# A change to a kernel

A Trainium2 kernel in raw Bass. Each change is traced through the code before it is run; then its result is given, and at the end why.

## The inputs

From the reference program:

~~~python
kernel_name = 'mk_pixart_resid_d1_seqx_r8_8ba66b'
~~~

The reference program's inputs, by name, type and shape:

~~~text
x: float32 [128, 64, 128]
cond_1024: float32 [128, 128]
ctx_1024: float32 [128, 64, 128]
L0_xcond_attn1_wq: float32 [128, 1024]
L0_xcond_attn1_wk: float32 [128, 1024]
L0_xcond_attn1_wv: float32 [128, 1024]
L0_xcond_attn1_wo: float32 [1024, 128]
L0_xcond_attn1_bo: float32 [128]
L0_xcond_attn2_wq: float32 [128, 1024]
L0_xcond_attn2_wk: float32 [128, 1024]
L0_xcond_attn2_wv: float32 [128, 1024]
L0_xcond_attn2_wo: float32 [1024, 128]
L0_xcond_attn2_bo: float32 [128]
L0_xcond_ff_w1: float32 [128, 1024]
L0_xcond_ff_b1: float32 [1024]
L0_xcond_ff_w2: float32 [512, 128]
L0_xcond_ff_b2: float32 [128]
L0_xcond_norm1_w: float32 [128, 256]
L0_xcond_norm1_b: float32 [256]
L0_xcond_norm2_w: float32 [128, 256]
L0_xcond_norm2_b: float32 [256]
L0_xcond_norm3_w: float32 [128, 256]
L0_xcond_norm3_b: float32 [256]
L0_ffn_wqkv: float32 [24, 128]
L0_ffn_w1: float32 [8, 704, 128]
L0_ffn_w2: float32 [8, 128, 352]
~~~

## The kernel

This version passes the check below. Parts that the changes do not touch are left out, as marked.

~~~python
from contextlib import ExitStack
from itertools import count
import concourse.bass as bass
from concourse import mybir
F32 = mybir.dt.float32
F32R = mybir.dt.float32r
U32 = mybir.dt.uint32
ALU = mybir.AluOpType
ACT = mybir.ActivationFunctionType
AX_X = mybir.AxisListType.X
P = 128
EPS = 1e-5
def pixart_block_moe(nc, t_in, out):
    x_d, cond_d, ctx_d = t_in["x"], t_in["cond_1024"], t_in["ctx_1024"]
    B, S, D = x_d.shape
# ... lines 16 to 22 left out
    E, F2, _ = t_in["L0_ffn_w1"].shape
    F = F2 // 2
    CT = 512
    NT = CT // P
    NC = B * S // CT
# ... lines 28 to 40 left out
    NG = len(GROUPS)
# ... lines 42 to 49 left out
    rows_s = nc.dram_tensor("rows_s", [OFF[1] + E * REG[1] + P, RW], F32).ap()
# ... lines 51 to 53 left out
    with ctx:
        def sem(name):
            return ctx.enter_context(nc.semaphore(name))
        def sb(name, shape, dt=F32, where=ctx):
            return where.enter_context(nc.sbuf_tensor(name, shape, dt))
# ... lines 59 to 61 left out
        tri = sb("tri", [P, P])
        allone = sb("allone", [P, P])
        pri = sb("pri", [P, E])
        base = sb("base", [P, NG, E])
# ... lines 66 to 72 left out
        ms = sb("ms", [P, NT, E])
        mc = sb("mc", [P, NT, E])
        tot = sb("tot", [P, E])
        cnt = sb("cnt", [P, E])
# ... lines 77 to 82 left out
        rpos = sb("rpos", [P, NT, E])
# ... lines 84 to 167 left out
        psum = [ctx.enter_context(nc.psum_tensor(f"ps{i}", [P, CT], F32)) for i in range(8)]
        psS, psM, psT, psO = psum[0:2], psum[2], psum[4], psum[7]
        pstw = [psum[5:7], psum[2:4]]
        psH = psum[3]
        RINGS = ([*psum[5:7], psT, psH, *psS], [*psum[5:7], psT, psH, *psS], [*psum[5:7], psT, psH], [*psum[5:7], psH])
# ... lines 173 to 184 left out
        s_done, max_done, sub_done, exp_done = sem("s_done"), sem("max_done"), sem("sub_done"), sem("exp_done")
        sum_done, rec_done, prob_done = sem("sum_done"), sem("rec_done"), sem("prob_done")
        T_done, pt_done = sem("T_done"), sem("pt_done")
# ... lines 188 to 192 left out
        y1_done, y2_done, u_done, x1_done = sem("y1_done"), sem("y2_done"), sem("u_done"), sem("x1_done")
# ... lines 194 to 203 left out
        ff_done, gel, glu, glu_hi, glu_lo = sem("ff_done"), sem("gel"), sem("glu"), sem("glu_hi"), sem("glu_lo")
        f2_done, f2_out = sem("f2_done"), sem("f2_out")
# ... lines 206 to 210 left out
        made, rk, rx = sem("made"), sem("rk"), sem("rx")
        rt_ge, rt_idx, rt_gate, rt_id = sem("rt_ge"), sem("rt_idx"), sem("rt_gate"), sem("rt_id")
        rw_cp, pl_done, pl_out = sem("rw_cp"), sem("pl_done"), sem("pl_out")
# ... lines 214 to 220 left out
        ut_pe, ut_cp, y_pe, y_cp = sem("ut_pe"), sem("ut_cp"), sem("y_pe"), sem("y_cp")
# ... lines 222 to 227 left out
        def mm3(ps, w, m, first=True, last=True, add=False):
            for n, (i, j) in enumerate([(1, 0), (0, 1), (0, 0)]):
                mm = nc.tensor.matmul(ps, w(i), m(j), start=(first and n == 0), stop=(last and n == 2))
# ... lines 231 to 233 left out
        SR = [psum[i] for i in range(4)]
# ... lines 235 to 252 left out
        def tiles_at(i, u, h):
            return [n for n, at in enumerate(places) if isinstance(i, int) and at == (i, u, h)]
        def tiles_before(*at):
            return sum(p < at for p in places)
# ... lines 257 to 261 left out
        def ok(c):
            return not isinstance(c, int) or 0 <= c < NC
        def first(c):
            return isinstance(c, int) and c == 0
        def c_last(c):
            return isinstance(c, int) and c == NC - 1
        def live(i, u):
            return ok(i) if u < 2 else ok(i - 1)
        def before(i, u):
            return (i, u - 1) if u else (i - 1, 3)
        def after(i, u):
            return (i, u + 1) if u < 3 else (i + 1, 0)
        def seq(i, u):
            if first(i):
                return u
            if isinstance(i, int) and i == NC:
                return 4 * NC - 4 + u
            return 4 * i - 2 + u
        def rounds(engine, body):
            for i in range(4):
                body(i)
            with engine.Fori(4, NC - 1) as i:
                body(i)
            for i in range(NC - 1, NC + 3):
                body(i)
        def k_count(i, u, h):
            return HG * seq(i, u) + h + 1
        EARLY = 2
        def t_count(i, u, p):
            return 8 * seq(i, u) + 2 * p + 2
        def t_free(i, u, p):
            return [(tt_done, t_count(i, u, p))]
# ... lines 294 to 300 stand in the diff
        for n in (3 * E, E * E, E, E, E):
            parts.append(oT[:, room:room + NT * n].rearrange("p (t n) -> p t n", t=NT))
            room += NT * n
        assert room <= CT
        mixed, qk4, rt_max, rt_sum, rt_dot = parts
        qk4 = qk4.rearrange("p t (a b) -> p t a b", a=E)
        tmp2 = tmp[:].rearrange("p t d -> p (t d)")
        def tmp_free(i, u):
            if u == 0 and ok(i - 3):
                return [(glu_lo, FT * (i - 2))]
            if u == 1 and ok(i - 3):
                return [(st_x1, 16 * (i - 2)), (nrm[3], i - 2)]
            if u == 2 and ok(i - 2):
                return [(st_u, 16 * (i - 1))]
            if u == 3 and ok(i - 2):
                return [(glu_lo, FT * (i - 2) + 1)]
            return []
        HH = HG // 2
        def tt_tile(p, s):
            return tt[:, :, p * P + 64 * s:p * P + 64 * s + 64]
        def head_at(m):
            return HH * (m % 2) + m // 2
        def by_head(bank):
            return bank[:].rearrange("p (m q) -> p m q", m=HG)
        @block.sync
        def _(sp):
            for a in range(2):
                for k, n in enumerate(("wq", "wk", "wv")):
                    sp.dma_start(raw[a][k][:], t_in[f"L0_xcond_attn{a + 1}_{n}"]).then_inc(ld_w[a], 16)
# ... lines 330 to 332 left out
            for n in range(3):
                sp.dma_start(rawn[:, n, :], t_in[f"L0_xcond_norm{n + 1}_w"]).then_inc(ld_m, 16)
                sp.dma_start(brow[:, n, :], t_in[f"L0_xcond_norm{n + 1}_b"].unsqueeze(0)).then_inc(ld_m, 16)
            sp.dma_start(raw1[:], t_in["L0_xcond_ff_w1"]).then_inc(ld_m, 16)
            sp.dma_start(raw2[:], t_in["L0_xcond_ff_w2"].rearrange("(t p) n -> p t n", p=P)).then_inc(ld_m, 16)
            for a in range(2):
                sp.dma_start(b_o[:, a:a + 1], t_in[f"L0_xcond_attn{a + 1}_bo"].unsqueeze(1)).then_inc(ld_b, 16)
            sp.dma_start(b_1[:], t_in["L0_xcond_ff_b1"].rearrange("(t p) -> p t", p=P), allow_slow_non_contiguous=True).then_inc(ld_b, 16)
            sp.dma_start(b_2[:], t_in["L0_xcond_ff_b2"].unsqueeze(1)).then_inc(ld_b, 16)
# ... lines 342 to 366 left out
            def load_tile(n, reg):
# ... lines 368 to 370 left out
                at = sp.snap(reg, donate=True, min_val=0, max_val=rows_s.shape[0] - P)
                return rows_s[bass.ds(at, P), :]
# ... lines 373 to 392 left out
            def round_(i):
# ... lines 394 to 417 left out
                elif ok(i - 1):
# ... lines 419 to 430 left out
                elif ok(i):
                    load_mod(i, 1)
                if ok(i - 1):
                    if not first(i - 1):
                        sp.wait_ge(t_done, 8 * (seq(i - 1, 3) + 1))
# ... lines 436 to 442 left out
                if ok(i):
                    sp.wait_ge(y1_done, i + 1)
# ... lines 445 to 511 left out
        def _(pe):
            pe.wait_ge(consts, 3)
            pe.wait_ge(identity, 2)
            for n, tile in enumerate(tiles):
# ... lines 516 to 523 left out
                elif tile[0] in "MV":
# ... lines 525 to 532 left out
                elif tile[0] == "R":
                    pe.wait_ge(ld_m, 160)
                    mm = nc.tensor.transpose(ps[:, 0:3 * E], rawr[:], ident[0:3 * E, 0:3 * E])
                elif tile[0] == "C":
# ... lines 537 to 542 left out
            def wait(w):
                pe.wait_ge(*w)
# ... lines 545 to 554 left out
            def scores(i, u, p):
                n = 4 * seq(i, u) + p
# ... lines 557 to 560 left out
                if not (isinstance(n, int) and n < 2):
                    pe.wait_ge(sub_done, n - 1)
# ... lines 563 to 569 left out
            def turn(i, u, p):
                n = 4 * seq(i, u) + p
                if not (isinstance(n, int) and n < 1):
                    pe.wait_ge(pt_done, n)
                pe.wait_ge(prob_done, n + 1)
                for k in range(4):
                    mm = nc.tensor.transpose(psT[:, k * P:(k + 1) * P], pr[:, p, k * P:(k + 1) * P], ident[:])
                mm.then_inc(T_done, 1)
            def weigh(i, u, p):
                n = 4 * seq(i, u) + p
# ... lines 580 to 584 left out
                pe.wait_ge(pt_done, n + 1)
                if p >= 2:
                    for w in t_free(i, u, p - 2):
                        wait(w)
# ... lines 589 to 603 left out
                if h == HG - 1:
                    mm.then_inc(o_done, 1)
            def turn4(bank, done, src):
                for k in range(4):
                    mm = nc.tensor.transpose(bank[:, k * P:(k + 1) * P], src(k), ident[:])
                mm.then_inc(done, 1)
            def back(c, ready, done):
                pe.wait_ge(ready, c + 1)
                turn4(psM, done, lambda k: oT[:, k * P:(k + 1) * P])
            def ln_turn(c, k):
                pe.wait_ge(*((nrm[3], c + 1) if k == 3 else (mods[k], 2 * c + 2)))
                turn4(psM, hx[k], lambda t: rows[:, 0, t, 0:D] if k == 3 else (h1 if k == 0 else htm)[:, t, :])
            def glu_up(c, f):
                n = FT * c + f
                if not (isinstance(n, int) and n < 1):
                    pe.wait_ge(glu, n)
                if c_last(c) and f == 0:
                    other = max(m for m in range(tiles_before(*glu_from)) if pair(m) == 1)
                    pe.wait_ge(sil_done, other + 1)
                    pe.wait_ge(u_done2, other + 1)
                for bank, col in ((psS[0], f * P), (psS[1], DFF + f * P)):
                    mm = mm3(bank[:], lambda k: W1[:, k, col:col + P], lambda k: h3[:, k, :])
                mm.then_inc(ff_done, 1)
            def glu_down(c, f):
                pe.wait_ge(glu_lo, FT * c + f + 1)
                mm3(psM[:], lambda k: W2[:, k, f, :], lambda k: gl[:, k, :], first=f == 0, last=f == FT - 1).then_inc(f2_done, 1)
            def router(c):
                for t in range(NT):
# ... lines 632 to 646 stand in the diff
                    pe.wait_ge(eu_act, m - 1)
                return psS[m % 2]
            def expert_turn(e):
                r = e % RAWS
                if e == 0:
                    pe.wait_ge(sub_done, 4 * seq(NC - 1, 3) + 4)
                    pe.wait_ge(glu, FT * (NC - 2))
                pe.wait_ge(ld_e[r], 48 * (e // RAWS + 1))
                bank = expert_bank(e, 0)
                for j in range(4):
                    mm = nc.tensor.transpose(bank[:, j * P:(j + 1) * P], raw_1[:, r, j, :], ident[:])
                mm.then_inc(eu_pe, 1)
                bank = expert_bank(e, 1)
                nc.tensor.transpose(bank[:, 0:P], raw_1[:, r, 4, :], ident[:])
                nc.tensor.transpose(bank[:, P:P + 64], raw_1[0:64, r, 5, :], ident[0:64, 0:64])
                mm = nc.tensor.transpose(bank[:, P + 64:2 * P + 64], raw_2[:, r, 0:P], ident[:])
                mm.then_inc(eu_pe, 1)
                bank = expert_bank(e, 2)
                nc.tensor.transpose(bank[:, 0:P], raw_2[:, r, P:2 * P], ident[:])
                mm = nc.tensor.transpose(bank[0:F - 2 * P, P:2 * P], raw_2[:, r, 2 * P:F], ident[:])
                mm.then_inc(eu_pe, 1)
            WEf = WE[:].rearrange("p e f -> p (e f)")
            bA, bG, bX, bU, bY = (psum[3], psum[0]), (psum[4], psum[1]), psum[5], psum[6], psum[7]
            kept = [pe.alloc_register(f"kept{r}") for r in range(2)]
            def expert(reg):
                return pe.snap(reg, donate=True, min_val=0, max_val=(E - 1) * WS)
            def turn_x(n, r, nth):
                pe.wait_ge(xl[r], 16 * nth)
# ... lines 675 to 677 left out
            def up(n, r, v):
                pe.wait_ge(xt_cp, n + 1)
                used = pair_user(n) if isinstance(n, int) else n - 2
                if isinstance(n, int) and n < EARLY_TILES and pair(n) == 1 and places[n] > glu_to and places[used] < glu_from:
                    pe.wait_ge(glu, FT * NC)
# ... lines 683 to 718 left out
                regs, vs, earlier = opened
                n = n0 + k
                up(n, r, vs[k])
                if nth_next is not None:
                    turn_x(n + 1, (r + 1) % TB, nth_next)
                if not (first(n0) and k < 1):
                    turn_u(n - 1, (r - 1) % TB)
                if not (first(n0) and k < 2):
                    down(n - 2, (r - 2) % TB, vs[k - 2] if k >= 2 else earlier[k])
            def tiles_pe(n0, d, last=False):
                opened = open_tiles(n0, TB)
                for k in range(TB):
                    tile_pe(opened, n0, k, k, None if last and k == TB - 1 else d + 1 + (k + 1) // TB)
                if last:
                    turn_u(TILES - 1, TB - 1)
                    for k in (2, 1):
                        down(TILES - k, TB - k, opened[1][TB - k])
                close_tiles(opened)
            def first_tile():
                pe.wait_ge(tb_done, 1)
                pe.wait_ge(w_pad, 2)
                pe.wait_ge(eu_act, 3 * E)
                pe.wait_ge(o_out[1], NC)
                turn_x(0, 0, 1)
            def slot(i, u):
                here, last, then = live(i, u), live(*before(i, u)), live(*after(i, u))
                li, lu = before(i, u)
                for p in range(NT):
# ... lines 747 to 752 stand in the diff
                    if p >= 1 and last:
                        if p == 2:
                            for w in misc_free(li, lu):
                                wait(w)
                        weigh(li, lu, p - 1)
                    if here:
                        if p == 0 and u == 3 and ok(i - 2):
                            pe.wait_ge(glu, FT * (i - 2) + 1)
                        if p == 0 and u == 0 and ok(i - 3):
                            pe.wait_ge(glu, FT * (i - 2))
                        scores(i, u, p)
                    if p == 0 and u == 0 and ok(i - 3):
                        glu_down(i - 3, FT - 1)
                def next_key(h):
                    if h < len(RINGS[u]):
                        bank = RINGS[u][h]
                        if last:
                            for w in [(pt_done, 4 * seq(li, lu) + 4)] if bank is psT else [] if bank in psS else t_free(li, lu, 3 if bank is psH else 2):
                                wait(w)
                        if here and bank in psS:
                            pe.wait_ge(sub_done, 4 * seq(i, u) + 4)
                    keys(*after(i, u), h)
                if last:
                    weigh(li, lu, 3)
                def misc(lag, stage, evacuated=None):
                    if ok(i - lag):
                        if last and evacuated is None:
                            for w in t_free(li, lu, 3):
                                wait(w)
                        for w in misc_free(i, u)[:evacuated] if evacuated else misc_free(li, lu):
                            wait(w)
                        stage(i - lag)
                def turn_context(c):
                    pe.wait_ge(ld_c, 16 * (c + 1))
                    turn4(psM, cx, lambda k: c_in[:, k, :])
                def fill(i, u, h):
                    for n in tiles_at(i, u, h):
                        if n == 0:
                            first_tile()
                        n0 = tiles_before(i, u, 0)
                        if n == n0:
                            opened_now.append(open_tiles(n0, tiles_before(*after(i, u), 0) - n0))
# ... lines 795 to 802 stand in the diff
                    if last:
                        pe.wait_ge(pt_done, 4 * seq(li, lu) + 4)
                    turn4(psT, back1, lambda k: oT[:, k * P:(k + 1) * P])
                for h in range(HG):
# ... lines 807 to 813 stand in the diff
                            pe.wait_ge(o_out[0], i + 1)
                            if last:
                                pe.wait_ge(pt_done, 4 * seq(li, lu) + 4)
                            turn4(psT, back1, lambda k: oT[:, k * P:(k + 1) * P])
                    for k, (at, lag, name, _) in enumerate(stages):
# ... lines 819 to 825 stand in the diff
                    if last and h >= 2:
                        project(li, lu, h - 2)
                    if isinstance(i, int) and (i, u) == (NC, 0):
                        expert_turn(h)
                    if u == 2 and h == 3 and ok(i - 2):
                        if here:
                            pe.wait_ge(sub_done, 4 * seq(i, u) + 4)
# ... lines 833 to 841 stand in the diff
                    project(li, lu, HG - 1)
                fill(i, u, HG)
                if isinstance(i, int) and opened_now:
                    close_tiles(opened_now.pop())
            pe.wait_ge(mods[0], 2)
            turn4(psM, hx[0], lambda t: h1[:, t, :])
            for h in range(HG):
                keys(0, 0, h)
            rounds(pe, lambda i: [slot(i, u) for u in range(4)])
            tiles_pe(EARLY_TILES, EARLY_TILES // TB)
            with pe.Fori(EARLY_TILES // TB + 1, START[1]) as d:
                tiles_pe(TB * d, d)
            pe.wait_ge(tb_done, 2)
            with pe.Fori(START[1], START[2] - 1) as d:
                tiles_pe(TB * d, d)
            tiles_pe(TILES - TB, START[2] - 1, last=True)
        @block.scalar
        def _(act):
            def copy(o, i):
                return nc.scalar.activation(o, i, ACT.Copy)
            for n, tile in enumerate(tiles):
                ps = SR[n % 4]
                act.wait_ge(su_pe, n + 1)
                if tile[0] == "T":
                    _, a, k, g = tile
                    op = copy(wT[a][k][:, 4 * g:4 * g + 2, :].rearrange("p a b -> p (a b)"), ps[:, 0:2 * P])
                elif tile[0] == "M":
                    _, a, g = tile
                    op = copy(Mw[a][:, 0, 8 * (g // 2) + g % 2:8 * (g // 2) + 8:2, :], ps[:].rearrange("p (a b) -> p a b", a=4))
                elif tile[0] == "V":
                    _, a, g = tile
                    op = copy(Vw[a][:, 8 * (g // 2) + g % 2:8 * (g // 2) + 4:2, :], ps[:, 0:2 * P].rearrange("p (a b) -> p a b", a=2))
                elif tile[0] == "R":
                    op = copy(WR[:, 0, :], ps[:, 0:3 * E])
                elif tile[0] == "C":
# ... lines 877 to 884 left out
            def exp(i, u, p):
                act.wait_ge(sub_done, 4 * seq(i, u) + p + 1)
                nc.scalar.activation(pr[:, p, :], pr[:, p, :], ACT.Exp, scale=SCALE).then_inc(exp_done, 1)
            def turn_hi(i, u, p):
                n = 4 * seq(i, u) + p
# ... lines 890 to 892 left out
                copy(pt[:, p % 2, :], psT[:]).then_inc(pt_done, 1)
            def weigh_hi(i, u, p):
                n = 4 * seq(i, u) + p
                if p == 0 and not (isinstance(n, int) and n < 1):
                    act.wait_ge(o_done, seq(i, u))
                pst = pstw[p % 2]
                for s in range(2):
                    act.wait_ge(t_done, 2 * n + 1 + s)
                    copy(tt_tile(p, s), by_head(pst[s])).then_inc(tt_done, 1)
# ... lines 902 to 904 left out
            def out_attn(c, a):
                act.wait_ge(o_done, seq(c + 1 if a else c, 2 * a + 1) + 1)
# ... lines 907 to 916 left out
            def ln_hi(c, k):
# ... lines 918 to 920 left out
                if k < 2:
                    copy(hf[k][:], psM[:]).then_inc(hx_hi[k], 1)
                if k != 1:
                    copy((hk if k == 0 else h3)[:, 0, :], psM[:]).then_inc(hx_hi[k], 1)
# ... lines 925 to 933 left out
            def glu_split(c, f):
                n = FT * c + f
                act.wait_ge(glu, n + 1)
# ... lines 937 to 939 left out
            def out_glu(c):
# ... lines 941 to 946 left out
                nc.scalar.activation(oT[:], psM[:], ACT.Identity, bias=b_2[:, 0:1]).then_inc(f2_out, 1)
            def mix_out(c):
                act.wait_ge(rm_done, c + 1)
                copy(oT[:, 0:NT * 3 * E], psM[:, 0:NT * 3 * E]).then_inc(mix_cp, 1)
# ... lines 951 to 956 left out
            def gate_exp(c):
# ... lines 958 to 965 left out
            def tm_split(c):
                act.wait_ge(mods[0], 2 * c + 2)
                if not first(c):
                    act.wait_ge(t_done, 8 * (seq(c - 1, 1) + 1))
                copy(h_tm[:], h1[:]).then_inc(tm_done, 1)
            def context(c):
                act.wait_ge(cx, c + 1)
                copy(cT[:, 0, :], psM[:]).then_inc(cx_hi, 1)
            bA, bX, bY = (psum[3], psum[0]), psum[5], psum[7]
# ... lines 975 to 984 left out
            def weigh_y(n, r, nth):
                act.wait_ge(y_pe, n + 1)
                if not first(nth):
                    act.wait_ge(st_yo[r], 16 * nth)
                nc.scalar.activation(yo[:, r, :], bY[:, 0:D], ACT.Copy, scale=xr[:, r, D:D + 1]).then_inc(y_cp, 1)
            def step_act(n, r, nth, last=False):
                if not last:
                    copy_x(n + 1, r + 1)
                silu(n, r)
                if not (isinstance(n, int) and n < 2):
                    weigh_y(n - 2, (r - 2) % TB, nth)
            def fill(i, u, h):
                for n in tiles_at(i, u, h):
                    if n == 0:
                        copy_x(0, 0)
                    step_act(n, n % TB, (n - 2) // TB)
            def tiles_act(d, last=False):
                for r in range(TB):
                    step_act(TB * d + r, r, d if r >= 2 else d - 1, last and r == TB - 1)
            def slot(i, u):
                here, last, then = live(i, u), live(*before(i, u)), live(*after(i, u))
                li, lu = before(i, u)
                for p in range(NT):
                    if last:
                        turn_hi(li, lu, p)
                    if u == 0 and p == 0 and ok(i - 3):
                        out_glu(i - 3)
                    if p >= 1 and here:
# ... lines 1013 to 1027 stand in the diff
                            stage(i - lag)
                    if u == 3 and ok(i - 2):
                        if h in (2, 4, 6):
                            glu_act(i - 2, h // 2)
                        if h in (3, 5, 7):
                            glu_split(i - 2, h // 2)
                    if h < HG and then:
                        keys_hi(*after(i, u), h)
                    if isinstance(i, int) and (i, u) == (NC, 0) and h < HG:
                        expert_copy(h)
                    if h < HG:
                        fill(i, u, h)
                if last and lu == 1:
                    out_attn(li, 0)
                if last and lu == 3:
                    out_attn(li - 1, 1)
                fill(i, u, HG)
            ln_hi(0, 0)
            for h in range(HG):
                keys_hi(0, 0, h)
            rounds(act, lambda i: [slot(i, u) for u in range(4)])
            tiles_act(EARLY_TILES // TB)
            with act.Fori(EARLY_TILES // TB + 1, START[2] - 1) as d:
                tiles_act(d)
            tiles_act(START[2] - 1, last=True)
            weigh_y(TILES - 2, TB - 2, START[2] - 1)
            weigh_y(TILES - 1, TB - 1, START[2] - 1)
        @block.vector
        def _(dve):
# ... lines 1057 to 1060 left out
            for n, tile in enumerate(tiles):
# ... lines 1062 to 1066 left out
                elif tile[0] == "V":
                    _, a, g = tile
                    op = nc.vector.tensor_copy(Vw[a][:, 8 * (g // 2) + 4 + g % 2:8 * (g // 2) + 8:2, :], ps[:, 2 * P:].rearrange("p (a b) -> p a b", a=2))
                elif tile[0] == "M":
# ... lines 1071 to 1073 left out
                elif tile[0] == "R":
                    op = tensor(WR[:, 1, :], ps[:, 0:3 * E], f32(WR[:, 0, :]), ALU.subtract)
                elif tile[0] == "C":
                    op = nc.vector.tensor_copy(condT[:, B // 2:], ps[:, B // 2:B])
                else:
                    op = nc.vector.tensor_scalar(emb[:, tile[1], 0:D], ps[:, 0:D], 1.0, None, ALU.add)
# ... lines 1080 to 1086 left out
            def peak(i, u, p):
                n = 4 * seq(i, u) + p
# ... lines 1089 to 1091 left out
                tensor(heads(pr[:, p, :]), heads(psS[p % 2][:]), mx[:, p % 2, :].unsqueeze(2).broadcast_to([P, HG, 64]), ALU.subtract).then_inc(sub_done, 1)
            def total(i, u, p):
                n = 4 * seq(i, u) + p
                dve.wait_ge(exp_done, n + 1)
                nc.vector.tensor_reduce(sm[:, p, :], heads(pr[:, p, :]), AX_X, ALU.add).then_inc(sum_done, 1)
                dve.wait_ge(sum_done, n + 1)
                nc.vector.reciprocal(sm[:, p, :], sm[:, p, :]).then_inc(rec_done, 1)
            def ln_stats(k, c, src):
# ... lines 1100 to 1104 left out
                tensor(v[:, 0, :], me, mo, ALU.add).then_inc(stat[k], 1)
                tensor(v[:, 1, :], me, mo, ALU.subtract).then_inc(stat[k], 1)
                tensor(v[:, 2, :], M2e, M2o, ALU.add).then_inc(stat[k], 1)
# ... lines 1108 to 1111 left out
                tensor(v[:, 0, :], v[:, 2, :], v[:, 3, :], ALU.add).then_inc(stat[k], 1)
                dve.wait_ge(stat[k], z + 10)
                nc.vector.tensor_scalar(v[:, 5, :], v[:, 0, :], 1.0 / D, None, ALU.mult).then_inc(stat[k], 1)
                nc.vector.tensor_scalar(v[:, 6, :], v[:, 0, :], 1.0 / D, EPS, ALU.mult, ALU.add).then_inc(stat[k], 1)
# ... lines 1116 to 1123 left out
            def ln1(c):
# ... lines 1125 to 1135 left out
                tensor(h1[:], h1[:], mod[:, :, D:2 * D], ALU.add).then_inc(mods[0], 1)
            def ln_lo(c, k):
                dve.wait_ge(hx_hi[k], 2 * c + 2 if k == 0 else c + 1)
                dst = hk if k == 0 else h3
                tensor(dst[:, 1, :], psM[:], f32(dst[:, 0, :]), ALU.subtract).then_inc(hx_lo[k], 1)
            tiles3 = lambda ap: ap.rearrange("p (t d) -> p t d", t=NT)
            def after_attn1(c):
                dve.wait_ge(back1, c + 1)
                dve.wait_ge(ld_xn, 16 * c + 16)
                tensor(res[:], tiles3(psT[:]), res[:], ALU.add).then_inc(y1_done, 1)
            def norm2(c):
# ... lines 1147 to 1149 left out
                elif c == 1:
                    dve.wait_ge(hx[1], 1)
                ln_norm(1, res, htm)
            def after_attn2(c):
# ... lines 1154 to 1157 left out
                tensor(tmp[:], tiles3(psM[:]), res[:], ALU.add).then_inc(y2_done, 1)
# ... lines 1159 to 1165 left out
            def after_glu(c):
# ... lines 1167 to 1170 left out
                tensor(tmp[:], tiles3(psM[:]), res[:], ALU.add).then_inc(x1_done, 1)
# ... lines 1172 to 1179 left out
            def glu_mul(c, f):
                dve.wait_ge(gel, FT * c + f + 1)
                nc.vector.scalar_tensor_tensor(tmp2, psS[0][:], b_1[:, f:f + 1], tmp2, ALU.add, ALU.mult).then_inc(glu, 1)
# ... lines 1183 to 1185 left out
            def context(c):
                dve.wait_ge(cx_hi, c + 1)
                tensor(cT[:, 1, :], psM[:], f32(cT[:, 0, :]), ALU.subtract).then_inc(cx_lo, 1)
# ... lines 1189 to 1191 left out
            def router_sum(c):
                dve.wait_ge(rt_exp, c + 1)
                nc.vector.tensor_reduce(rt_sum, qk4, AX_X, ALU.add).then_inc(rt_tot, 1)
            def router_dot(c):
                dve.wait_ge(rt_mul, c + 1)
                nc.vector.tensor_reduce(rt_dot, qk4, AX_X, ALU.add).then_inc(rt_dotted, 1)
                dve.wait_ge(rt_tot, c + 1)
                nc.vector.reciprocal(rt_sum, rt_sum).then_inc(rt_rec, 1)
            PTE = [P, NT, E]
            def over(ap):
                return ap.unsqueeze(2).broadcast_to(PTE)
            def rstep(c, n, op):
                op.then_inc(rk, 1)
                dve.wait_ge(rk, RS * c + n)
            def pick(c, n, logits, k):
                rstep(c, n, nc.vector.tensor_reduce(rtop[:, k, :], logits, AX_X, ALU.max))
                rstep(c, n + 1, tensor(req[:], logits, over(rtop[:, k, :]), ALU.is_equal))
                rstep(c, n + 2, tensor(req[:], req[:], pri[:].unsqueeze(1).broadcast_to(PTE), ALU.mult))
                rstep(c, n + 3, nc.vector.tensor_reduce(rfe[:], req[:], AX_X, ALU.max))
                rstep(c, n + 4, tensor(mk[:, k], req[:], over(rfe[:]), ALU.is_equal))
            def top_first(c):
                dve.wait_ge(rt_done, c + 1)
                pick(c, 1, rt_o[:], 0)
            def top_second(c):
                rstep(c, 6, nc.vector.scalar_tensor_tensor(rl[:], mk[:, 0], -3e38, rt_o[:], ALU.mult, ALU.add))
                pick(c, 7, rl[:], 1)
            def counts(c):
                rstep(c, 12, tensor(rdf[:], rtop[:, 1, :], rtop[:, 0, :], ALU.subtract))
                rstep(c, 13, tensor(ms[:], mk[:, 0], mk[:, 1], ALU.add))
                if isinstance(c, int) and c == GROUPS[0][1]:
                    nc.vector.tensor_copy(tot[:], mc[:, 0, :]).then_inc(rx, 1)
                    dve.wait_ge(rx, 2)
                    nc.vector.memset(mc[:, 0, :], 0.0).then_inc(rx, 1)
                    dve.wait_ge(rx, 3)
# ... lines 1226 to 1236 stand in the diff
                rstep(c, 19, nc.vector.tensor_reduce(ridf[:], rsel[:], AX_X, ALU.add))
                if not first(c):
                    dve.wait_ge(st_rows, 16 * 2 * NT * c)
                nc.vector.tensor_copy(ridx[:], ridf[:]).then_inc(rt_idx, 1)
            def gates(c):
                dve.wait_ge(rt_ge, c + 1)
                rstep(c, 20, nc.vector.tensor_scalar(rden[:], rdf[:], 1.0, None, ALU.add))
                rstep(c, 21, nc.vector.reciprocal(rows[:, 0, :, D], rden[:]))
                tensor(rows[:, 1, :, D], rdf[:], rows[:, 0, :, D], ALU.mult).then_inc(rt_gate, 1)
            tbn = [0]
            def tstep(op):
                op.then_inc(tb, 1)
                tbn[0] += 1
                dve.wait_ge(tb, tbn[0])
            def table_a(g, pause):
                n = CT * (GROUPS[g][1] - GROUPS[g][0]) // P
                dve.wait_ge(pl_out, NC if g else GROUPS[0][1] + 1)
                tstep(nc.vector.tensor_scalar(tb3[0:1, 3, 0:n], jj[0:1, 0:n], float(P), None, ALU.mult))
                nc.vector.tensor_tensor(tb1[0:1, :, 0:n], cnt[0:1].unsqueeze(2).broadcast_to([1, E, n]),
                                        tb3[0:1, 3, 0:n].unsqueeze(1).broadcast_to([1, E, n]), ALU.is_gt).then_inc(tb, 1)
                tbn[0] += 1
                if g:
                    dve.wait_ge(st_pad, 16 * E)
                tensor(rl[:, 0, :], cnt[:], padbase[:, g, :], ALU.add).then_inc(tb, 1)
                tbn[0] += 1
                dve.wait_ge(tb, tbn[0])
                nc.vector.tensor_copy(pidx[:], rl[:, 0, :]).then_inc(tb_pad, 1)
                pause()
                tstep(nc.vector.tensor_reduce(tl[0:1], tb1[0:1, :, 0:n], AX_X, ALU.add))
            def table_b(g, pause):
                pause()
                tstep(nc.vector.tensor_copy(cum[0:1, 0:1], tl[0:1, 0:1]))
                for e in range(1, E):
                    if e % 2:
                        pause()
                    tstep(tensor(cum[0:1, e:e + 1], cum[0:1, e - 1:e], tl[0:1, e:e + 1], ALU.add))
            def table_c(g, pause):
                n = TB * BODIES[g]
                shape = [1, n, E]
                ge, at = tb2[0:1, 0, 0:n], tb2[0:1, 1, 0:n]
                pause()
                tstep(tensor(ge, jj[0:1, 0:n].unsqueeze(2).broadcast_to(shape), cum[0:1].unsqueeze(1).broadcast_to(shape), ALU.is_ge))
                pause()
                tstep(nc.vector.tensor_reduce(tb3[0:1, 0, 0:n], ge, AX_X, ALU.add))
                pause()
                tstep(tensor(at, ge, tl[0:1].unsqueeze(1).broadcast_to(shape), ALU.mult))
                pause()
                tstep(nc.vector.tensor_reduce(tb3[0:1, 1, 0:n], at, AX_X, ALU.add))
            def table_d(g, pause):
# ... lines 1286 to 1293 left out
                tstep(tensor(local, local, row, ALU.mult))
                pause()
                tstep(nc.vector.tensor_scalar(row, expert, float(REG[g]), float(OFF[g]), ALU.mult, ALU.add))
                pause()
                tstep(tensor(row, row, local, ALU.add))
                pause()
                tstep(nc.vector.tensor_copy(rowtab[0:1, own], row))
                pause()
                tstep(nc.vector.tensor_scalar(before_, expert, float(E - 1), float(WS), ALU.min, ALU.mult))
                nc.vector.tensor_copy(wtab[0:1, own], before_).then_inc(tb_done, 1)
            bG, bU = (psum[4], psum[1]), psum[6]
            def gate_mul(n, r):
                dve.wait_ge(sil_done, n + 1)
                if not (isinstance(n, int) and n < 2):
                    dve.wait_ge(ut_pe, n - 1)
                tensor(ux[:, r % 2, 0:F], bG[pair(n) if isinstance(n, int) else r % 2][:, 0:F], sl[:, r % 2, :], ALU.mult).then_inc(u_done2, 1)
            def copy_u(n, r):
                dve.wait_ge(ut_pe, n + 1)
                if not (isinstance(n, int) and n < 2):
                    dve.wait_ge(y_pe, n - 1)
                nc.vector.tensor_copy(uT[:, r % 2, :], bU[:, 0:3 * P]).then_inc(ut_cp, 1)
            def tile_dve(n):
                if n >= 1:
                    copy_u(n - 1, (n - 1) % TB)
                gate_mul(n, n % TB)
            def no_pause():
                pass
            def slot(i, u):
# ... lines 1322 to 1331 stand in the diff
                        peak(i, u, p)
                    if u == 1 and p == 0 and ok(i - 3):
                        norm4(i - 3)
                    if p >= 4 - EARLY and here:
                        total(i, u, p + EARLY - 4)
                def stats2(c):
                    dve.wait_ge(y1_done, c + 1)
                    ln_stats(1, c, res)
                def stats3(c):
                    dve.wait_ge(y2_done, c + 1)
                    ln_stats(2, c, tmp)
# ... lines 1343 to 1349 stand in the diff
                    if u == 3 and ok(i - 2) and h in (4, 6, 8):
                        glu_split_lo(i - 2, h // 2 - 1)
                    for at, lag, stage in hooks:
                        if at == h and ok(i - lag):
                            stage(i - lag)
                    if h < NT - EARLY and here:
                        total(i, u, h + EARLY)
                    for n in tiles_at(i, u, h):
                        tile_dve(n)
                if isinstance(i, int) and (i, u) == (NC, 1):
                    table_a(0, no_pause)
                    table_b(0, no_pause)
                if isinstance(i, int) and (i, u) == (NC, 2):
                    table_c(0, no_pause)
                    table_d(0, no_pause)
                if isinstance(i, int) and (i, u) == (NC, 3):
                    dve.wait_ge(eu_act, 3 * E)
                    nc.vector.memset(WE[F - 2 * P:, :, 2 * F + 2 * P:WS], 0.0).then_inc(w_pad, 1)
                    dve.wait_ge(s_done, 32 * NC)
                    nc.vector.memset(ux[:, :, F:3 * P], 0.0).then_inc(w_pad, 1)
            ln1_stats(0)
            ln1(0)
            ln_lo(0, 0)
            rounds(dve, lambda i: [slot(i, u) for u in range(4)])
            def combine(q, nth, done):
                dve.wait_ge(ld_cb[q], 48 * nth)
                tensor(cb[q][0][:], cb[q][0][:], cb[q][1][:], ALU.add).then_inc(cb_sum, 1)
                dve.wait_ge(cb_sum, done)
                tensor(cb[q][0][:], cb[q][0][:], cb[q][2][:], ALU.add).then_inc(cb_done, 1)
# ... lines 1379 to 1404 left out
        def _(pool):
            nc.gpsimd.memset(ident[:], 0.0).then_inc(identity, 1)
            pool.wait_ge(identity, 1)
            nc.gpsimd.affine_select(out=ident[:], in_=ident[:], compare_op=ALU.not_equal, fill=1.0, base=0,
                                    pattern=[[-1, P]], channel_multiplier=1).then_inc(identity, 1)
            nc.gpsimd.memset(allone[:], 1.0).then_inc(made, 1)
            nc.gpsimd.memset(tri[:], 1.0).then_inc(made, 1)
            nc.gpsimd.memset(mc[:], 0.0).then_inc(rx, 1)
# ... lines 1413 to 1416 left out
            nc.gpsimd.affine_select(out=tri[:], in_=tri[:], compare_op=ALU.is_gt, fill=0.0, base=0,
# ... lines 1418 to 1420 left out
            def number(dst, pattern, start, by):
# ... lines 1422 to 1424 left out
                nc.gpsimd.iota(src, pattern=pattern, base=start, channel_multiplier=by).then_inc(made, 1)
# ... lines 1426 to 1433 left out
            for g in range(NG):
                number(base[:, g, :], [[REG[g], E]], OFF[g], 0)
# ... lines 1436 to 1442 left out
            def prob(i, u, p):
                pool.wait_ge(rec_done, 4 * seq(i, u) + p + 1)
                v = pr[:, p, :].rearrange("p (h k) -> p h k", h=HG)
                tensor(v, v, sm[:, p, :].unsqueeze(2).broadcast_to([P, HG, 64]), ALU.mult).then_inc(prob_done, 1)
# ... lines 1447 to 1449 left out
            def ln1_rstd(c):
# ... lines 1451 to 1458 left out
                tensor(v[:, 10, :], v[:, 9, :], eps[:], ALU.add).then_inc(rstd[0], 1)
                pool.wait_ge(rstd[0], 5 * c + 4)
                tensor(v[:, 11, :], v[:, 10, :], half[:], ALU.pow).then_inc(rstd[0], 1)
            def modulate(c, k):
# ... lines 1463 to 1466 left out
                tensor(htm[:], htm[:], mod[:, :, D:2 * D], ALU.add).then_inc(mods[k], 1)
            def add_x(c):
                pool.wait_ge(nrm[2], c + 1)
                pool.wait_ge(ld_xa, 16 * c + 16)
                tensor(tmp[:], tmp[:], res[:], ALU.add).then_inc(u_done, 1)
            def pairs(ap, axis):
                return ap.unsqueeze(axis).broadcast_to([P, NT, E, E])
# ... lines 1474 to 1488 left out
            def row_ids(c):
# ... lines 1490 to 1494 left out
                tensor(rows_u[:, :, :, D + 1], idf[:], rows_u[:, :, :, D + 2], ALU.add).then_inc(rt_id, 1)
            def rows_ready(c):
# ... lines 1497 to 1501 left out
                tensor(idf[:], idf[:], chunk_ids[:], ALU.add).then_inc(rt_id, 1)
# ... lines 1503 to 1511 left out
            def tag(n, r, nth):
# ... lines 1513 to 1515 left out
                tensor(tg[:, r:r + 1], xr_u[:, r, D + 1:D + 2], xr_u[:, r, D + 2:D + 3], ALU.add).then_inc(tg_cp, 1)
# ... lines 1517 to 1528 left out
            def tiles_pool(d, last=False):
                for r in range(TB):
                    step_pool(TB * d + r, r, d, None if last and r >= TB - 2 else d + (r + 2) // TB)
            bound = pool.snap(2 * B * S - 1)
            def slot(i, u):
                here, last, then = live(i, u), live(*before(i, u)), live(*after(i, u))
                li, lu = before(i, u)
# ... lines 1536 to 1542 left out
                for h in range(HG + 1):
                    if h < NT and here:
                        prob(i, u, h)
                    for at, lag, stage in hooks:
                        if at == h and ok(i - lag):
# ... lines 1548 to 1570 left out
            tiles_pool(START[2] - 1, last=True)
# ... lines 1572 to 1595 left out
~~~

## The check

Each version is built for the chip and then run in the instruction-level simulator with its race detector on. The run must end, and the outputs must be finite and agree with the reference within bounds. A version can fail by a data race, a semaphore race, a deadlock, NaN or inf, wrong values, a read of memory that it has not written, or a refusal by the build. The simulator fills memory that was never written with NaN and refuses most reads of bytes that still belong to an earlier tile.

## Change 1, to the kernel above

~~~diff
--- before.py
+++ after.py
@@ -294,7 +294,9 @@
         STAGES = (((2, 1, "ln2", hx_hi[1]), (4, 1, "context", cx_lo), (6, 3, "backf", x1_done)),
                   ((2, 2, "back2", y2_done), (4, 3, "ln4", hx_lo[3]), (7, 3, "router", mix_cp)),
                   ((2, 2, "ln3", hx_lo[2]), (6, -1, "ln1", hx_lo[0])),
-                  ((1, 3, "place", pl_out), (None, 2, "glu", f2_out),))
+                  ((None, 2, "glu", f2_out),))
+        def place_bank(c):
+            return (psum[7], 2 * P) if isinstance(c, int) and c > NC - 3 else (psT, 0)
         def misc_free(i, u):
             return [(done, i - lag + 1) for _, lag, _, done in STAGES[u] if ok(i - lag)]
         parts, room = [], 0
@@ -632,15 +634,16 @@
                     mm = mm3(psM[:, t * 3 * E:(t + 1) * 3 * E], lambda k: h3[:, k, t * P:(t + 1) * P], lambda k: WR[:, k, :])
                 mm.then_inc(rm_done, 1)
             def place(c):
+                bank, at = place_bank(c)
                 pe.wait_ge(rk, RS * c + 16)
                 counted = isinstance(c, int) and c in (GROUPS[0][1], NC - 1)
                 if counted:
                     pe.wait_ge(rx, 3)
                     sums = [tot[:]] if c == GROUPS[0][1] else [mc[:, NT - 1, :], ms[:, NT - 1, :]]
                     for k, m in enumerate(sums):
-                        nc.tensor.matmul(psM[:, NT * E:NT * E + E], allone[:], m, start=k == 0, stop=k == len(sums) - 1)
-                nc.tensor.matmul(psM[:, 0:NT * E], tri[:], ms[:].rearrange("p t e -> p (t e)"), start=True, stop=False)
-                nc.tensor.matmul(psM[:, 0:NT * E], allone[:], mc[:].rearrange("p t e -> p (t e)"), start=False, stop=True).then_inc(pl_done, 1)
+                        nc.tensor.matmul(bank[:, at + NT * E:at + NT * E + E], allone[:], m, start=k == 0, stop=k == len(sums) - 1)
+                nc.tensor.matmul(bank[:, at:at + NT * E], tri[:], ms[:].rearrange("p t e -> p (t e)"), start=True, stop=False)
+                nc.tensor.matmul(bank[:, at:at + NT * E], allone[:], mc[:].rearrange("p t e -> p (t e)"), start=False, stop=True).then_inc(pl_done, 1)
             def expert_bank(e, k):
                 m = 3 * e + k
                 if m >= 2:
@@ -747,6 +750,8 @@
                     if last:
                         if u == 0 and p == 0 and ok(i - 1):
                             pe.wait_ge(y1_done, i)
+                        if u == 0 and p == 0 and ok(i - 4):
+                            pe.wait_ge(pl_out, i - 3)
                         if p == 0 and here and u > 0:
                             pe.wait_ge(kp_done, k_count(i, u, max(h for h in range(HG) if key_bank(u, h) is psT)))
                         turn(li, lu, p)
@@ -795,8 +800,6 @@
                         tile_pe(opened_now[0], n0, n - n0, n % TB, (n + 1) // TB + 1)
                 opened_now = []
                 glu_here = u == 3 and ok(i - 2)
-                if glu_here and here:
-                    pe.wait_ge(sub_done, 4 * seq(i, u) + 4)
                 stages = STAGES[u]
                 if u == 3 and not glu_here and ok(i):
                     pe.wait_ge(o_out[0], i + 1)
@@ -807,7 +810,7 @@
                     if then:
                         next_key(h)
                     if glu_here and h == 2:
-                        for w in (t_free(li, lu, 3) if last else []) + misc_free(li, lu) + ([(pl_out, i - 2)] if ok(i - 3) else []):
+                        for w in (t_free(li, lu, 3) if last else []) + misc_free(li, lu):
                             wait(w)
                         glu_down(i - 2, 0)
                         if ok(i):
@@ -819,7 +822,7 @@
                         if at == h:
                             misc(lag, {"ln1": lambda c: ln_turn(c, 0), "ln2": lambda c: ln_turn(c, 1),
                                        "ln3": lambda c: ln_turn(c, 2), "ln4": lambda c: ln_turn(c, 3),
-                                       "context": turn_context, "router": router, "place": place,
+                                       "context": turn_context, "router": router,
                                        "back2": lambda c: back(c, o_out[1], back2),
                                        "backf": lambda c: back(c, f2_out, backf)}[name],
                                  None if not any(ok(i - l) for _, l, _, _ in stages[:k]) else sum(ok(i - l) for _, l, _, _ in stages[:k]))
@@ -833,9 +836,17 @@
                         pe.wait_ge(hx_lo[2], i - 1)
                         glu_up(i - 2, 0)
                     if glu_here and h in (1, 3, 5):
+                        if here and h == 1:
+                            pe.wait_ge(sub_done, 4 * seq(i, u) + 4)
                         glu_up(i - 2, h // 2 + 1)
                     if glu_here and h in (4, 6):
                         glu_down(i - 2, h // 2 - 1)
+                    if u == 3 and h == 4 and ok(i - 3):
+                        if ok(i):
+                            pe.wait_ge(y1_done, i + 1)
+                        elif last:
+                            pe.wait_ge(pt_done, 4 * seq(li, lu) + 4)
+                        place(i - 3)
                     fill(i, u, h)
                 if last:
                     project(li, lu, HG - 2)
@@ -1013,15 +1024,15 @@
                         exp(i, u, p - 1)
                     if p >= 1 and last:
                         weigh_hi(li, lu, p - 1)
+                if last:
+                    weigh_hi(li, lu, 3)
                 if here:
                     exp(i, u, 3)
-                if last:
-                    weigh_hi(li, lu, 3)
                 hooks = {0: ((1, 0, tm_split), (3, 1, lambda c: ln_hi(c, 1)), (5, 1, context)),
                          1: ((5, 3, lambda c: ln_hi(c, 3)), (6, 3, rows_copy), (8, 3, mix_out)),
                          2: ((3, 2, lambda c: ln_hi(c, 2)), (5, 2, lambda c: glu_act(c, 0)), (6, 2, lambda c: glu_split(c, 0)),
                              (0, 3, router_exp), (8, -1, lambda c: ln_hi(c, 0))),
-                         3: ((1, 3, gate_exp),)}[u]
+                         3: ((3, 3, gate_exp),)}[u]
                 for h in range(HG + 1):
                     for at, lag, stage in hooks:
                         if at == h and ok(i - lag):
@@ -1226,11 +1237,12 @@
                 for t in range(1, NT):
                     rstep(c, 13 + t, tensor(mc[:, t, :], mc[:, t - 1, :], ms[:, t - 1, :], ALU.add))
             def place_out(c):
+                bank, at = place_bank(c)
                 dve.wait_ge(pl_done, c + 1)
                 g = int(isinstance(c, int) and c >= GROUPS[0][1])
                 if isinstance(c, int) and c in (GROUPS[0][1], NC - 1):
-                    nc.vector.tensor_copy(cnt[:], psM[:, NT * E:NT * E + E])
-                tensor(rpos[:], psM[:, 0:NT * E].rearrange("p (t e) -> p t e", t=NT), base[:, g, :].unsqueeze(1).broadcast_to(PTE), ALU.add).then_inc(pl_out, 1)
+                    nc.vector.tensor_copy(cnt[:], bank[:, at + NT * E:at + NT * E + E])
+                tensor(rpos[:], bank[:, at:at + NT * E].rearrange("p (t e) -> p t e", t=NT), base[:, g, :].unsqueeze(1).broadcast_to(PTE), ALU.add).then_inc(pl_out, 1)
                 rstep(c, 17, tensor(mc[:, 0, :], mc[:, NT - 1, :], ms[:, NT - 1, :], ALU.add))
                 dve.wait_ge(pl_out, c + 1)
                 rstep(c, 18, tensor(rsel[:], mk[:], rpos[:].unsqueeze(1).broadcast_to([P, 2, NT, E]), ALU.mult))
@@ -1322,10 +1334,6 @@
                 here, last, then = live(i, u), live(*before(i, u)), live(*after(i, u))
                 li, lu = before(i, u)
                 for p in range(NT):
-                    if u == 3 and p == 2 and ok(i - 3):
-                        top_second(i - 3)
-                    if u == 3 and p == 3 and ok(i - 3):
-                        counts(i - 3)
                     if u == 2 and p == 2 and ok(i - 3):
                         router_peak(i - 3)
                     if here:
@@ -1343,7 +1351,7 @@
                 hooks = {0: ((5, 1, context), (7, 3, after_glu)),
                          1: ((3, 2, after_attn2), (4, 2, stats3), (5, 3, lambda c: ln_lo(c, 3)), (6, 2, norm3), (8, -1, ln1_stats)),
                          2: ((2, 3, router_sum), (4, 3, router_dot), (3, 2, lambda c: ln_lo(c, 2)), (4, -1, ln1), (6, 2, lambda c: glu_mul(c, 0)), (7, 2, lambda c: glu_split_lo(c, 0)), (8, -1, lambda c: ln_lo(c, 0)), (8, 3, top_first)),
-                         3: ((2, 3, place_out), (3, 0, after_attn1), (4, 0, stats2), (6, 3, gates), (7, 0, norm2))}[u]
+                         3: ((0, 3, top_second), (1, 3, counts), (3, 0, after_attn1), (4, 0, stats2), (5, 3, place_out), (6, 3, gates), (7, 0, norm2))}[u]
                 for h in range(HG + 1):
                     if u == 3 and ok(i - 2) and h in (3, 5, 7):
                         glu_mul(i - 2, h // 2)
~~~

### Trace

1. The diff, hunk by hunk.
 - STAGES[3] loses `(1, 3, "place", pl_out)`. New `place_bank`: psum[7] at column 2P for c = NC-2 and NC-1, otherwise psT (psum[4]) at 0.
 - PE `place` writes that bank instead of psM (psum[2]).
 - PE slot, u=0, p=0: new wait `pl_out, i - 3` before `turn`.
 - The `sub_done` wait before the head loop of u=3 goes.
 - The glu_down(i-2, 0) wait list loses pl_out.
 - "place" leaves the stage table.
 - `sub_done` returns at h=1 before glu_up. `place(i - 3)` is called at u=3, h=4 behind y1_done or pt_done.
 - ACT: weigh_hi(li,lu,3) goes ahead of exp(i,u,3), and gate_exp goes from h=1 to h=3.
 - DVE `place_out` reads the new bank.
 - DVE: top_second and counts go from p=2, 3 to h=0, 1; place_out goes from h=2 to h=5.

2. psM without place. `for w in (t_free(li, lu, 3) if last else []) + misc_free(li, lu)` guards glu_down(i-2,0). The pl_out wait existed for place's data in psM, and no version of `place_bank` returns psum[2]. misc_free(i,3) now lists only f2_out, which covers glu's own evacuation before weigh p=2 in the next slot. Nothing else of place remains in psM.

3. psT, write side, middle trip i=5, u=3. turn p=0..3 of (5,2) fills psT and ACT copies it out. At h=2, `turn4(psT, back1, ...)` runs behind pt_done. DVE after_attn1(5) reads psT at h=3 and raises y1_done to 6. At h=4 PE waits `y1_done, i + 1` = 6, then place(2) writes. Do keys use psT here? RINGS[3] is `[*psum[5:7], psH]`, so psT is not in this slot's ring. The write is ordered behind every reader.

4. psT, next writer. Slot (6,0), p=0: `pe.wait_ge(pl_out, i - 3)` waits for 3. place_out(2) makes the third pl_out increment, on the instruction that reads psT. First trip: place(0) at i=3, then slot (4,0) has ok(0) and waits for 1. In the Fori, ok is true for a symbolic i from 4 up, where c = i-4 ≥ 0. Boundaries agree.

5. Tail on psT, i=NC, c=NC-3. ok(NC) is false, so `elif last` applies: live(NC,2)=ok(NC-1) holds, and PE waits pt_done 4*seq(NC,2)+4 with seq = 4NC-2. back1 is not issued for this i; the earlier one was covered by `y1_done, i` at (NC,0). Slot (NC+1,0) then waits pl_out NC-2, exactly place_out(NC-3). psum[4] is also bG[0], but first_tile waits `o_out[1], NC`, which needs the projection made in slot (NC+1,0), after that wait. No expert tile meets this place.

6. Tail on psum[7], c=NC-2 at (NC+1,3) and c=NC-1 at (NC+2,3). No wait is taken in the new block, since ok(i) and last are both false. Who held columns 256 onward? psO, read by out_attn. back2 at (NC+1,1) waits `o_out[1]` at NC on PE, so psO has been read by then. Between the two places: place(NC-1) waits rk RS*c+16, which DVE reaches only after place_out(NC-2) and its own pl_out wait. Those bytes are ordered.

7. psum[7] beside the expert tiles. weigh_y reads `bY[:, 0:D]` with bY = psum[7], and D fits the 128-column transpose, so it lies in 0:128; place's columns begin at 256. Bytes are disjoint. The bits: the Trainium skill (PSUM — Partial Sum Buffer) says a starting matmul clears bits over the whole bank, not data. place's groups are issued whole, and down (lines left out) is called whole on the same PE stream, so no open group is cut.

8. The bank itself. Does anything keep place away from a running weigh_y, or down away from place_out? No y_cp wait precedes place. If a tile sits at h=3, down(n-2) is followed at once by place while ACT may read bY. The same PSUM page says two engines on one bank and quadrant collide even at disjoint columns. `places` is left out, so whether a tile sits close enough is not printed. In the setup, ACT reads `ps[:, 0:2 * P]` and DVE `ps[:, 2 * P:]` of one bank for "V" tiles. That fits a byte-level check, but DVE's waits are left out. This stays an open risk.

9. sub_done moved. Who writes psS in u=3 after scores and before h=1? glu_up f=0 belongs to u=2, h=3; next_key at u=3 has no psS bank. The first writer in the head loop is glu_up(i-2,1) at h=1, directly behind the moved `pe.wait_ge(sub_done, 4 * seq(i, u) + 4)`. Closed by that line.

10. Deadlock at u=3. DVE h=0, 1: top_second and counts use DVE steps, with total(2), total(3) needing exp, issued by ACT before its head loop. rk reaches RS*c+16 at h=1. DVE h=3: glu_mul(1) needs ACT h=2, which needs PE h=1; after_attn1 needs PE back1 at h=2. PE h=4: glu_down(1) needs glu_lo from DVE h=4, then y1_done from h=3, then place. DVE h=5: glu_mul(2) rests on PE h=3, then place_out rests on PE h=4. PE h=5 glu_up(3) needs that glu_mul, which precedes place_out. No cycle. gates at h=6 needs rt_ge from ACT h=3; gate_exp's own waits are left out, but rdf is made by counts at h=1. Pool's hooks are left out; prob of this slot feeds only the next slot's turn.

11. ACT order. weigh_hi(li,lu,3) waits t_done of PE weigh(3), which needs pt_done of turn_hi p=3 and tt_done of p=1, both issued earlier on ACT. scores(i,u,3) before it waits `sub_done, n - 1`, produced by DVE peak. DVE totals inside its p loop reach only exp 0 and 1, which ACT issues at p=1, 2. Nothing in front of weigh(3) needs exp(i,u,3), so the swap does not block.

12. Step numbering and data. rk runs 6-11, 12-16, 17-19, 20-21 in the same order as before, so counts match constants. ms and mc are rewritten by counts only after place_out(c-1) waited pl_done. The counted branch uses at+NT*E to at+NT*E+E in both place and place_out, same bank by the same function. GROUPS[0][1] must lie where c is an int; table_a waits its pl_out, whose slot is unchanged. table_a(0) at (NC,1) follows on the DVE stream.

13. Weighing. Every byte-level order closes; no cycle appears. The riskiest new access is place in psum[7] beside bY, closed by the column offset `(psum[7], 2 * P)` for bytes but not for the bank. A bank-level race report there is the main alternative. The forecast is a pass.

Verdict before the run: it passes the check (chance of passing: 64 in 100).

### Result

The version failed with a data race.

~~~text
PsumBankConflict: PSUM bank conflict (core 0): PE WRITE(ps7) and the earlier Activation READ(ps7) both use PSUM bank 7, partitions 0-31, and nothing orders them: the earlier instruction is Activation instruction #2008 and engine PE is only synchronized with Activation instructions through #2007.
Prior Instruction I-11996 : ACT Activation wait:S[st_yo5]>=32 out=[dt.float32@yo_set+640:[[1024, 128], [1, 128]]] in=[dt.float32@ps7_set:[[512, 128], [1, 128]], 0, dt.float32@xr_set+788:[[1056, 128], [1, 1]], 0] func=ActivationFunctionType.Copy  update:S[y_cp]++1
Current Instruction I-6211 :  PE Matmult wait:S[rk]>=310 out=[dt.float32@ps7_set+256:[[512, 128], [1, 32]]] in=[dt.float32@ms_set:[[32, 128], [1, 32]], dt.float32@tri_set:[[128, 128], [1, 128]]] start_tensor_calc=True stop_tensor_calc=False tile_size=(128, 128) tile_position=(0, 0) 
~~~

## Trying a fix

Step 8 found it: PE WRITE(ps7) at +256, behind `rk`>=310, is `place`; Activation #2008 is `weigh_y` reading `bY`. PE is synchronized only through #2007. A `y_cp` wait must precede `place`, and a `pl_out` wait the next tile's `down`; `place` moves after h=4's `fill`, since `place_out` follows that tile.

~~~diff
--- before.py
+++ after.py
@@ -842,4 +842,8 @@
                     if glu_here and h in (4, 6):
                         glu_down(i - 2, h // 2 - 1)
+                    late = u == 3 and isinstance(i, int) and i > NC
+                    if late and h == 5:
+                        pe.wait_ge(pl_out, i - 2)
+                    fill(i, u, h)
                     if u == 3 and h == 4 and ok(i - 3):
                         if ok(i):
@@ -847,6 +851,7 @@
                         elif last:
                             pe.wait_ge(pt_done, 4 * seq(li, lu) + 4)
+                        if late:
+                            pe.wait_ge(y_cp, tiles_before(i, u, h + 1) - 2)
                         place(i - 3)
-                    fill(i, u, h)
                 if last:
                     project(li, lu, HG - 2)
~~~

After h=4's `fill`, PE has issued `down` for all but the last two tiles begun, so `tiles_before(i, u, h + 1) - 2` counts every `weigh_y` then due. The `pl_out` wait holds the next `down` behind `place_out`, which DVE issues at h=5 before that position's tiles. No printed wait forms a cycle. The remaining risk is a left-out wait, such as the `yo` stores behind `st_yo`, or a second conflict that the first hid. Chance of passing: 83 in 100.

The patched version passed the check.

The run confirms that both waits together leave no conflict on ps7 that the check sees, and no deadlock; the patched version was not run on a chip. This cures the fault. It lets late `place` work run neither beside `weigh_y` nor beside the next `down`; `place_bank` stays as changed. No run tested the `y_cp` wait, the `pl_out` wait or the move behind `fill` alone. The body of `down` and the list `places` are left out, so it is inferred that `down` writes `bY`, and which tiles these waits meet is not printed.

## Why change 1 failed

The check's message gives the deciding rule: accesses by two engines to one PSUM bank and quadrant need an order, even at disjoint columns. Before the change, `place` wrote psM, a bank in none of the expert tiles' lists, and `misc_free` and `pl_out` kept its other users apart.

On a chip an overlap in time would raise `PSUM_COLLISION`, and the read would mostly return wrong data; whether the two overlap here was not run.

The trace in hindsight. Step 8 found the place: "No y_cp wait precedes place", and it cited the bank rule. It then softened this with "That fits a byte-level check", inferred from the setup's "V" copies. Those copies show nothing about the checker, as the step itself allowed: their DVE waits are left out. Its "followed at once by place" does not hold for NC-2: at (NC+1,3) `glu_down(i - 2, 1)` and its `glu_lo` wait stand between. ACT issues the `weigh_y` of a tile at h=3 only after that position's `glu_split`, so the `glu_lo` wait need not cover it. Step 13 said truly that `(psum[7], 2 * P)` closes the risk "for bytes but not for the bank"; its fault was to forecast a pass with the bank still open.

The printed code sufficed to see that the order is missing, though not to place the tile: `places` is left out, as step 8 said. `fill` can issue tiles inside late slots, and `place` waits there only on `rk` (plus `rx` when counted), neither of them an ACT count.

Step 8's other worry, a later `down` beside `place_out`, was sound by the same rule, though no message named it; in the patched version the `pl_out` wait before h=5's `fill` orders that pair. The psT place for NC-3 remains, and step 5's `pl_out` and `o_out[1]` order still covers it.

To carry over. When a change moves a matmul output into a PSUM bank that another pipeline still uses, look for an order, direct or through another engine's waits, against every other engine's access to that bank and quadrant, both before the new write and after its read; disjoint columns do not replace it.
